# A change to a kernel

A Trainium2 kernel in raw Bass. Each change is traced through the code before it is run; then its result is given, and at the end why.

## The inputs

From the reference program:

~~~python
kernel_name = 'mk_perceiver_d1_seqx_r4_608c2c'
~~~

The reference program's inputs, by name, type and shape:

~~~text
x: float32 [64, 32, 256]
ctx_1024: float32 [64, 257, 256]
L0_xattn_Wq: float32 [256, 256]
L0_xattn_bq: float32 [256]
L0_xattn_Wk: float32 [256, 256]
L0_xattn_bk: float32 [256]
L0_xattn_Wv: float32 [256, 256]
L0_xattn_bv: float32 [256]
L0_xattn_Wo: float32 [256, 256]
L0_xattn_bo: float32 [256]
L0_attn_Wq: float32 [256, 256]
L0_attn_bq: float32 [256]
L0_attn_Wk: float32 [256, 256]
L0_attn_bk: float32 [256]
L0_attn_Wv: float32 [256, 256]
L0_attn_bv: float32 [256]
L0_attn_Wo: float32 [256, 256]
L0_attn_bo: float32 [256]
L0_ffn_Wr: float32 [8, 256]
L0_ffn_br: float32 [8]
L0_ffn_W1: float32 [8, 1024, 256]
L0_ffn_b1: float32 [8, 1024]
L0_ffn_W2: float32 [8, 256, 1024]
L0_ffn_b2: float32 [8, 256]
L0_ffn_gamma: float32 [256]
L0_ffn_beta: float32 [256]
~~~

## The kernel

This version passes the check below. Parts that the changes do not touch are left out, as marked.

~~~python
from contextlib import ExitStack
import numpy as np
import concourse.bass as bass
from concourse import mybir
P = 128
B, T, D, S = 64, 32, 256, 257
SP = S + 1
H, HD = 16, 16
TOK = B * T
NT = TOK // P
C = D // P
BLK = 4
NB = NT // BLK
HH = H // C
# ... lines 15 to 18 left out
SLOT = 256
NS = (2 * TOK + E * (SLOT - 1)) // SLOT
GF = 2
NG = FC // GF
# ... lines 23 to 34 left out
def build_consts():
# ... lines 36 to 42 left out
    cols["parity"] = np.stack([p // HD % 2 == 0, p // HD % 2 == 1], 1)
# ... lines 44 to 46 left out
    cols["steps"] = np.tile(SLOT * np.arange(TOK // SLOT), (P, 1))
# ... lines 48 to 52 left out
    for name, length, down, factor in (("k", S, True, 1.0), ("q", T, False, HD ** -0.5)):
        pos = np.arange(length, dtype=np.float32)
        scale = base[None, :] ** (pos[:, None] / np.float32(D))
        if down:
            scale = np.float32(1.0) / scale
        angle = pos[:, None] * inv_freq[None, :]
        pair = p % HD // 2
        cos = (np.cos(angle) * scale * factor)[:, pair].T
        sin = (np.sin(angle) * scale * factor)[:, pair].T * np.where(p % 2 == 0, 1.0, -1.0)[:, None]
# ... lines 62 to 73 left out
def perceiver(nc, x, ctx_t, ctx_last, w_x, w_a, bias_cols, bias_rows, w_r, b_r, w_e, b_2, consts, out):
    with ExitStack() as stack:
        def sb(name, shape, dt=F32):
            return stack.enter_context(nc.sbuf_tensor(name, shape, dt))
        def sem(name):
            return stack.enter_context(nc.semaphore(name))
        x_rows = nc.dram_tensor("x_rows", (NS * SLOT, D), F32, kind="Internal").ap()
        y_rows = nc.dram_tensor("y_rows", (NS * SLOT, D), F32, kind="Internal").ap()
# ... lines 82 to 89 left out
        xnrm = sb("xnrm", [P, BLK, D])
        stats = sb("stats", [P, BLK, 6])
        mv = sb("mv", [P, BLK, 2])
        rstd = sb("rstd", [P, BLK])
        vareps = sb("vareps", [P, BLK])
        nhalf = sb("nhalf", [P, BLK])
        bvb = sb("bvb", [P, 2, C, P])
        ocorr = sb("ocorr", [P, 2, D])
        ps = stack.enter_context(nc.psum_tensor("ps", [P, 8, 512], F32))
# ... lines 99 to 101 left out
        ident, delta, parity = const("ident"), const("delta"), const("parity")
# ... lines 103 to 118 left out
        zn, total = 2 * 2 * C * HH * 2 * T, NS * SLOT * D // P
        NZERO = (total + zn - 1) // zn
        NPOS = 32
        def wait_apart(eng, semaphore, value):
            value = value if isinstance(value, int) else eng.to_reg(value)
            eng.wait_ge(s_x0, 16)
            eng.wait_ge(semaphore, value)
        def ln_stats(v, tile_of, n):
            for t in range(BLK):
                nc.vector.bn_stats(stats[:, t, :], tile_of(t)).then_inc(s_st, 1)
            wait_apart(v, s_st, 8 * n + 4)
            for t in range(BLK):
                nc.vector.bn_aggr(mv[:, t, :], stats[:, t, :]).then_inc(s_st, 1)
        def ln_apply(v, tile_of, n):
            v.wait_ge(s_rstd, 2 * n + 2)
            for t in range(BLK):
                nc.vector.tensor_scalar(xnrm[:, t, :], tile_of(t), mv[:, t, 0:1], rstd[:, t:t + 1],
                                        ALU.subtract, ALU.mult).then_inc(s_xn, 1)
        def ln_rstd(g, n):
            wait_apart(g, s_st, 8 * n + 8)
            nc.gpsimd.tensor_scalar(vareps[:], mv[:, :, 1], LN_EPS, None, ALU.add).then_inc(s_rstd, 1)
            g.wait_ge(s_rstd, 2 * n + 1)
            nc.gpsimd.tensor_tensor(rstd[:], vareps[:], nhalf[:], ALU.pow).then_inc(s_rstd, 1)
        def transpose_block(pe, n):
            for t in range(BLK):
                pe.wait_ge(s_xn, 4 * n + t + 1)
                for c in range(C):
                    ins = nc.tensor.transpose(ps[:, c, t * P:(t + 1) * P], xnrm[:, t, c * P:(c + 1) * P], ident)
                    if t == BLK - 1:
                        ins.then_inc(s_tr, 1)
        late = ExitStack()
        xT = late.enter_context(nc.sbuf_tensor("xT", [P, C, BLK * P], F32))
# ... lines 151 to 156 stand in the diff
        q_hl = asb("q_hl", [P, 2, C, TOK], F32R)
        clast = asb("clast", [P, C, B])
        vlast = asb("vlast", [P, C, B])
        raw = asb("raw", [P, 2, C, SP])
        cx = asb("cx", [P, 2, 2, C, SP], F32R)
        kb = asb("kb", [P, 2, C, SP])
# ... lines 163 to 169 stand in the diff
        room = asb("room", [P, 4 * 4 * SP])
        qb, qc, qs, qw = (room[:, 1024 * i:1024 * (i + 1)].rearrange("p (c t) -> p c t", c=C) for i in range(4))
        pexp = room[:].rearrange("p (s g k) -> p s g k", s=4, g=4)
        negmax = asb("negmax", [P, 4, 4])
        rsum = asb("rsum", [P, 4, 4])
        rrec = asb("rrec", [P, 2, 2, 4])
        pt = asb("pt", [P, 2, 2, 512])
        dg = asb("dg", [P, 2, 4, 2, 2, T])
        f1 = asb("f1", [P, 2, C, T])
        f2 = asb("f2", [P, 2, C, T])
        f3 = asb("f3", [P, C, 2, T])
        f4 = asb("f4", [P, C, 2, T])
# ... lines 182 to 194 left out
        s_kadd = sem("s_kadd")
        s_khl = sem("s_khl")
# ... lines 197 to 207 left out
        s_fin = sem("s_fin")
        J0, J1 = 1, 14
        def has(j, u, k):
            return not isinstance(j, int) or 0 <= 4 * j + u + k < B
        def cross_steps(eng, step):
            for b in range(-6, 4 * J0):
                step(b // 4, b % 4)
            with eng.Fori(J0, J1) as j:
                for u in range(4):
                    step(j, u)
            for b in range(4 * J1, B):
                step(b // 4, b % 4)
        def nth(j, m, slots, per):
            return (4 // slots * j + m // slots + 1) * per
        a_.close()
# ... lines 223 to 231 stand in the diff
        bq4 = bsb("bq4", [P, C])
        kbd = bsb("kbd", [P, 2, C, HH, P])
        qst = bsb("qst", [P, 2, C, P])
        vst = bsb("vst", [P, 2, D])
        top_a = bsb("top_a", [P, 2, H, 8])
        top_b = bsb("top_b", [P, H, 8])
        left_a = bsb("left_a", [P, H, T])
        left_b = bsb("left_b", [P, H, T])
        kept = bsb("kept", [P, 2, H, T])
        rmax = bsb("rmax", [P, 2, H])
        shifted = bsb("shifted", [P, 2, H, T])
        pr = bsb("pr", [P, 2, H, T])
        prs = bsb("prs", [P, H])
        prr = bsb("prr", [P, H])
        prn = bsb("prn", [P, H, T])
        prt = bsb("prt", [P, 2, H, T])
        g1 = bsb("g1", [P, C, 4, T])
        at2 = bsb("at2", [P, 2, C, P])
        st2 = bsb("st2", [P, 8])
        xn2 = bsb("xn2", [P, 2, D])
        xt2 = bsb("xt2", [P, 2, C, P])
# ... lines 253 to 257 left out
        s_qkev = sem("s_qkev")
        s_v2 = sem("s_v2")
        s_v2ev = sem("s_v2ev")
        s_b0 = sem("s_b0")
        kq_in = [sem(f"kq_in{i}") for i in range(2)]
        v_in = [sem(f"v_in{i}") for i in range(2)]
        s_S2 = sem("s_S2")
        s_top = sem("s_top")
        s_kept = sem("s_kept")
# ... lines 267 to 274 stand in the diff
        s_st2 = sem("s_st2")
        s_rs2 = sem("s_rs2")
        s_xn2 = sem("s_xn2")
        s_tr2 = sem("s_tr2")
        s_xt2 = sem("s_xt2")
        s_rt = sem("s_rt")
        s_lg = sem("s_lg")
        x2n_in = [sem(f"x2n_in{i}") for i in range(2)]
        M0, M1 = 2, 6
        def has2(m, u, k):
            return not isinstance(m, int) or 0 <= 2 * m + u + k < NT
# ... lines 286 to 295 left out
        def blocks(eng, body):
            body(0)
            with eng.Fori(1, NB) as k:
                body(k)
        def ahead_blocks(eng, body):
            body(0)
            with eng.Fori(1, NB - 1) as k:
                body(k)
            body(NB - 1)
        def later(k):
            return not isinstance(k, int) or k > 0
        b_.close()
# ... lines 308 to 320 stand in the diff
        xhl = csb("xhl", [P, 2, 2, C, SLOT], F32R)
        hhl = csb("hhl", [P, NG, 2, GF, SLOT], F32R)
        bst = csb("bst", [P, 2, FC])
        ist = csb("ist", [P, 2], U32)
        b2s = csb("b2s", [E, D])
        room_at = [0]
        def small(shape):
            n = int(np.prod(shape[1:]))
# ... lines 329 to 335 left out
        rix = csb("rix", [P, NT, 8], U32)
# ... lines 337 to 347 left out
        over = small([P, E, TOK // SLOT])
# ... lines 349 to 353 left out
        eixu = csb("eixu", [P, NS], U32)
        posf = small([P, 2, NT])
        posu = csb("posu", [P, 2, NT], U32)
# ... lines 357 to 366 left out
        g_in = [sem(f"g_in{i}") for i in range(NB)]
# ... lines 368 to 394 left out
        def raw_part(slot, gr, w):
            rows = wraw[:, slot, 2 * D * GF * gr:2 * D * GF * (gr + 1)].rearrange("p (f w) -> p f w", f=GF)
            return rows[:, :, w * D:(w + 1) * D]
        def split_part(slot, part, gr, w):
            return whl[:, slot, part, GF * gr:GF * (gr + 1), w * D:(w + 1) * D]
# ... lines 400 to 408 left out
        stack.enter_context(late)
        block = stack.enter_context(nc.Block())
        @block.sync
        def _(sp):
            x_v = x.rearrange("(j p) c -> p j c", p=P)
            sp.dma_start(xs[:, 0:BLK], x_v[:, 0:BLK]).then_inc(s_x0, 16)
# ... lines 415 to 417 left out
            sp.dma_start(xs[:, BLK:NT], x_v[:, BLK:NT]).then_inc(s_load, 16)
# ... lines 419 to 433 left out
            def step(j, u):
                if has(j, u, 6):
                    m, slot = u + 6, (u + 6) % 2
                    if has(j, u, 4):
                        wait_apart(sp, s_split, 2 * (4 * j + u + 5))
                    sp.dma_start(raw[:, slot], ctx_t[ds(4 * j + m, 1)].rearrange("a p c s -> p (a c) s")).then_inc(ctx_in[slot], 16)
                if u % 2 == 1 and has(j, u, 0) and has(j, u, 4):
# ... lines 441 to 445 left out
            sp.wait_ge(zero_out, 16 * NZERO)
            fill_queries(0, 0)
            fill_queries(1, 2 * T)
            for b in range(-2, 4 * J0):
                step(b // 4, b % 4)
            with sp.Fori(J0, J1) as j:
                for u in range(4):
# ... lines 453 to 466 stand in the diff
                    slot = (u + 3) % 2
                    if has2(m, u, 1):
                        wait_apart(sp, s_S2, 2 * m + u + 2)
                    first = 256 * m + 128 * (u + 3)
                    sp.dma_start(qst[:, slot], qt_all[:, :, ds(first, P)]).then_inc(kq_in[slot], 16)
                    for h in range(HH):
                        rows = slice(HD * h, HD * (h + 1))
                        sp.dma_start(kbd[rows, slot, :, h, :], kt_all[rows, :, ds(first, P)]).then_inc(kq_in[slot], 16)
                if has2(m, u, 1):
                    slot = (u + 1) % 2
                    if has2(m, u, -1):
                        wait_apart(sp, s_pv2, 2 * m + u)
                    sp.dma_start(vst[:, slot], v_all[:, ds(2 * m + u + 1, 1), :].rearrange("p a d -> p (a d)")).then_inc(v_in[slot], 16)
                if has2(m, u, -1):
                    slot = (u + 1) % 2
                    wait_apart(sp, s_xn2, 2 * m + u)
                    sp.dma_start(x2n[:, ds(2 * m + u - 1, 1), :].rearrange("p a d -> p (a d)"), xn2[:, slot]).then_inc(x2n_in[slot], 16)
# ... lines 484 to 489 left out
            def step3(m, u):
                if has3(m, u, 3):
# ... lines 492 to 494 left out
                    sp.dma_start(xraw[:, slot], x_rows[ds(SLOT * (2 * m + u + 3), SLOT), :].rearrange("(a p) d -> p a d", p=P)).then_inc(x_in[slot], 16)
                if has3(m, u, -1):
                    slot = (u + 1) % 2
                    wait_apart(sp, s_yev, 2 * m + u)
                    sp.dma_start(y_rows[ds(SLOT * (2 * m + u - 1), SLOT), :].rearrange("(a p) d -> p a d", p=P), yst[:, slot]).then_inc(y_out[slot], 16)
            expert_steps(sp, step3)
            out_v = out.rearrange("(j p) c -> p j c", p=P)
            def store(k):
                wait_apart(sp, s_y, k + 1)
                sp.dma_start(out_v[:, ds(4 * k, 4), :], yo).then_inc(s_done, 16)
            blocks(sp, store)
            sp.wait_ge(s_done, 16 * NB)
        @block.gpsimd
        def _(g):
# ... lines 509 to 512 left out
            with g.Fori(1, NB) as k:
                ln_rstd(g, k)
            def step(j, u):
                if has(j, u, 2):
                    m, slot = u + 2, (u + 2) % 2
                    g.wait_ge(s_kev, 2 * (4 * j + m + 1))
                    if has(j, u, 0):
                        g.wait_ge(s_kw, 4 * j + u + 1)
                    nc.gpsimd.tensor_tensor(ks[:, slot], kb[:, slot], const("ksin").unsqueeze(1).to_broadcast([P, C, SP]),
                                            ALU.mult).then_inc(s_ks, 1)
                if u % 2 == 1 and has(j, u, 0):
# ... lines 524 to 526 left out
                    if has(j, u, -4):
                        g.wait_ge(s_L, pair - 1)
                    dl = delta.unsqueeze(1).unsqueeze(1).to_broadcast([P, 2, 4, T])
                    nc.gpsimd.tensor_tensor(dg[:, slot, :, 0].rearrange("p g b t -> p b g t"),
                                            pexp[:, u - 1:u + 1, :, S - 1:S].to_broadcast([P, 2, 4, T]), dl, ALU.mult).then_inc(s_dg, 1)
                    nc.gpsimd.tensor_tensor(dg[:, slot, :, 1].rearrange("p g b t -> p b g t"),
                                            rrec[:, slot].unsqueeze(3).to_broadcast([P, 2, 4, T]), dl, ALU.mult).then_inc(s_dg, 1)
                if u == 0 and has(j, u, 0):
                    g.wait_ge(s_set, 8)
                    g.wait_ge(s_xn, NT)
                    nc.gpsimd.tensor_tensor(xs[:, ds(j, 1), :].rearrange("p a d -> p (a d)"), xs[:, ds(j, 1), :].rearrange("p a d -> p (a d)"),
                                            ocorr[:, 0, :], ALU.add).then_inc(s_pset, 1)
                if has(j, u, 4):
                    m, slot = u + 4, (u + 4) % 2
                    wait_apart(g, ctx_in[slot], nth(j, m, 2, 16))
                    if has(j, u, 2):
                        g.wait_ge(s_V, 4 * j + u + 3)
                    nc.gpsimd.tensor_scalar(cx[:, slot, 0], raw[:, slot], 1.0, None, ALU.mult).then_inc(s_split, 1)
                    g.wait_ge(s_split, 2 * (4 * j + m) + 1)
                    nc.gpsimd.tensor_tensor(cx[:, slot, 1], raw[:, slot], cx[:, slot, 0].bitcast(F32), ALU.subtract).then_inc(s_split, 1)
            cross_steps(g, step)
            g.wait_ge(s_fin, B // 2)
            nc.gpsimd.memset(kbd[:], 0.0).then_inc(s_b0, 1)
            def block2(k):
                ln_rstd(g, k + NB)
                wait_apart(g, s_xn, 4 * (k + NB) + 4)
                rows = xs[:, ds(4 * k, 4), :]
# ... lines 554 to 559 stand in the diff
                    nc.gpsimd.tensor_scalar(st2[:, 2:3], st2[:, 1:2], LN_EPS, None, ALU.add).then_inc(s_rs2, 1)
                    g.wait_ge(s_rs2, 2 * n + 1)
                    nc.gpsimd.tensor_tensor(rstd[:, 0:1], st2[:, 2:3], nhalf[:, 0:1], ALU.pow).then_inc(s_rs2, 1)
                if has2(m, u, 1):
                    n, slot = 2 * m + u + 1, (u + 1) % 2
                    g.wait_ge(s_kept, 2 * n + 2)
                    if has2(m, u, -1):
                        g.wait_ge(s_e2, n - 1)
                    nc.gpsimd.tensor_tensor(shifted[:, slot], kept[:, slot], rmax[:, slot].unsqueeze(2).to_broadcast([P, H, T]),
                                            ALU.subtract).then_inc(s_sub, 1)
# ... lines 570 to 574 left out
            def scatter(n):
                if n < -1:
                    for t in range((n + 3) * NT // 2, (n + 4) * NT // 2):
                        for i in range(2):
                            nc.gpsimd.indirect_dma_start(x_rows, bass.IndirectOffsetOnAxis(posu[:, i, t:t + 1], 0), x2n[:, t, :], None).then_inc(rows_out, 16)
            def step3(m, u):
                n = 2 * m + u
                for q in range(NG):
# ... lines 583 to 592 left out
                    if has3(m, u, k):
                        slot = (u + k) % 2
                        g.wait_ge(s_w1hi, NG * (n + k) + gr + 1)
                        nc.gpsimd.tensor_tensor(split_part(slot, 1, gr, 0), raw_part(slot, gr, 0), split_part(slot, 0, gr, 0).bitcast(F32),
                                                ALU.subtract).then_inc(s_w1lo, 1)
# ... lines 598 to 600 left out
            for k in range(NB + 1):
                if k < NB:
                    for t in range(BLK * k, BLK * (k + 1)):
                        for i in range(2):
                            nc.gpsimd.indirect_dma_start(yg[:, i, t, :], None, y_rows, bass.IndirectOffsetOnAxis(posu[:, i, t:t + 1], 0)).then_inc(g_in[k], 16)
                if k:
                    ln_rstd(g, 2 * NB + k - 1)
        @block.scalar
        def _(act):
            act.wait_ge(s_first, 16 * NFIRST)
            def query_block(k):
                for c, done in enumerate((s_xta, s_xtd)):
                    act.wait_ge(s_tr, 2 * k + c + 1)
                    nc.scalar.copy(xT[:, c, :], ps[:, c, :]).then_inc(done, 1)
# ... lines 615 to 620 left out
            def step(j, u):
                if has(j, u, 0):
                    act.wait_ge(s_T, 2 * (4 * j + u) + 1)
                    if has(j, u, -2):
                        act.wait_ge(s_pv, 4 * j + u - 1)
                    nc.scalar.copy(pt[:, u % 2, 0], ps[:, 0, :]).then_inc(s_pt0, 1)
                if has(j, u, 1):
                    m, slot = u + 1, (u + 1) % 4
                    if has(j, u, -3):
# ... lines 630 to 636 left out
                if has(j, u, 3):
                    m, slot = u + 3, (u + 3) % 2
                    if has(j, u, 1):
                        act.wait_ge(s_kc, 4 * j + u + 2)
                        act.wait_ge(s_ks, 4 * j + u + 2)
                    for hf in range(C):
                        act.wait_ge(s_K, 2 * (4 * j + m) + hf + 1)
                        nc.scalar.activation(kb[:, slot, hf, :], ps[:, hf, 0:SP], ACT.Identity, bias=bcol[:, KX, hf:hf + 1]).then_inc(s_kev, 1)
                    act.wait_ge(s_V, 4 * j + m + 1)
                    if has(j, u, -1):
# ... lines 647 to 650 left out
            def block2(k):
                n = k + NB
                act.wait_ge(s_tr, 2 * n + 1)
                nc.scalar.copy(xT[:, 0, :], ps[:, 0, :]).then_inc(s_xta, 1)
                for i, (dst, bias, scale, hf) in enumerate(((qt_all, bq4, HD ** -0.5, 0), (qt_all, bq4, HD ** -0.5, 1),
                                                            (kt_all, bcol[:, KA], 1.0, 0), (kt_all, bcol[:, KA], 1.0, 1))):
                    act.wait_ge(s_qk, 4 * k + i + 1)
                    nc.scalar.activation(dst[:, hf, ds(512 * k, 512)], ps[:, (2, 3, 6, 7)[i], :], ACT.Identity, bias=bias[:, hf:hf + 1],
                                         scale=scale).then_inc(s_qkev, 1)
            blocks(act, block2)
# ... lines 661 to 666 stand in the diff
                    src = ps[:, 7, 0:D].rearrange("p (c t) -> p c t", c=C)
                    nc.scalar.copy(xt2[:, (u + 1) % 2], src).then_inc(s_xt2, 1)
                if has2(m, u, 1):
# ... lines 670 to 676 stand in the diff
            nc.scalar.activation(rexp, rdiff, ACT.Exp).then_inc(s_rexp, 1)
            def step3(m, u):
                n = 2 * m + u
                for q in range(NG):
                    k, gr = (q + SPLIT) // NG, (q + SPLIT) % NG
                    if has3(m, u, k):
                        slot = (u + k) % 2
                        if gr == 0:
# ... lines 685 to 689 left out
                    if has3(m, u, k):
# ... lines 691 to 698 left out
                        for f in range(GF):
                            src, bias = ps[:, gr % 2, f * SLOT:(f + 1) * SLOT], bst[:, slot, GF * gr + f:GF * gr + f + 1]
                            nc.scalar.activation(hhl[:, gr, 0, f], src, ACT.Relu, bias=bias)
                            nc.scalar.activation(h32[:, gr % 2, f], src, ACT.Relu, bias=bias).then_inc(s_relu, 1)
                    if q == 1 and has3(m, u, -1):
# ... lines 704 to 707 left out
                        nc.scalar.copy(yst[:, slot], ps[:, 4 + 2 * slot:6 + 2 * slot, 0:D]).then_inc(s_yev, 1)
# ... lines 709 to 715 left out
        def _(v):
# ... lines 717 to 721 left out
            def query_block(k):
                v.wait_ge(s_tr, 2 * k + 2)
                if isinstance(k, int) and k == 0:
# ... lines 725 to 728 left out
                    for w, src in ((wk_hl, wx[:, 1]), (wv_hl, wx[:, 2])):
                        nc.vector.tensor_tensor(w[:, 1], src, w[:, 0].bitcast(F32), ALU.subtract).then_inc(s_set, 1)
                    for i, col in enumerate((VX, VA)):
                        nc.vector.tensor_copy(bvb[:, i], bcol[:, col, :].unsqueeze(2).to_broadcast([P, C, P])).then_inc(s_set, 1)
                    v.wait_ge(s_load, 16 * NLOAD)
                if not isinstance(k, int) or k < NB - 1:
# ... lines 735 to 740 left out
                for dst, tab in ((qc, "qcos"), (qs, "qsin")):
                    nc.vector.tensor_tensor(by_pos(dst), by_pos(qb), const(tab).unsqueeze(1).to_broadcast([P, C * BLK * 4, T]),
                                            ALU.mult).then_inc(s_qd, 1)
# ... lines 744 to 746 left out
                nc.vector.tensor_tensor(by_latent(qb), by_pair(qc), by_pair(qw), ALU.add).then_inc(s_qd, 1)
# ... lines 748 to 750 left out
                nc.vector.tensor_tensor(q_hl[:, 1, :, ds(512 * k, 512)], qb, q_hl[:, 0, :, ds(512 * k, 512)].bitcast(F32),
                                        ALU.subtract).then_inc(s_qd, 1)
            ahead_blocks(v, query_block)
            v.wait_ge(s_corr_mm, 1)
            for i, row in enumerate((BOX, BOA)):
                nc.vector.tensor_tensor(ocorr[:, i, :], ps[:, 4, i * D:(i + 1) * D], brow[:, row, :], ALU.add).then_inc(s_set, 1)
            v.wait_ge(s_vlast_mm, 1)
            nc.vector.tensor_copy(vlast[:], ps[:, 5, 0:C * B].rearrange("p (c b) -> p c b", c=C)).then_inc(s_set, 1)
            def step(j, u):
                if u % 2 == 1 and has(j, u, 0):
                    pair, slot = 2 * j + u // 2, u // 2
                    v.wait_ge(s_exp, 4 * (4 * j + u + 1))
                    if has(j, u, -4):
                        v.wait_ge(s_dg, 2 * (pair - 1))
                    nc.vector.reciprocal(rrec[:, slot], rsum[:, u - 1:u + 1]).then_inc(s_rec, 1)
                if has(j, u, 0):
                    v.wait_ge(s_T, 2 * (4 * j + u) + 2)
                    if has(j, u, -2):
                        v.wait_ge(s_pv, 4 * j + u - 1)
                    nc.vector.tensor_copy(pt[:, u % 2, 1], ps[:, 1, :]).then_inc(s_pt1, 1)
                if has(j, u, 1):
                    m, slot = u + 1, (u + 1) % 4
                    if has(j, u, -3):
                        v.wait_ge(s_exp, 4 * (4 * j + u - 2))
                    for hf in range(C):
                        v.wait_ge(s_S, 2 * (4 * j + m) + hf + 1)
                        nc.vector.tensor_reduce(negmax[:, slot, 2 * hf:2 * hf + 2], ps[:, 3 + 2 * hf:5 + 2 * hf, 0:S], axis=AX,
                                                op=ALU.max, negate=True).then_inc(s_max, 1)
                if has(j, u, 2):
                    m, slot = u + 2, (u + 2) % 2
                    n = 4 * j + m
# ... lines 782 to 800 stand in the diff
                    sel = ps[:, 7, 256:512].rearrange("p (c w b t) -> p c w b t", c=C, w=2, b=2)
                    v.wait_ge(s_L, pair + 1)
                    nc.vector.tensor_scalar(f1[:].rearrange("p b c t -> p (b c) t"), both[:, :, :, 0, :].rearrange("p b c t -> p (b c) t"),
                                            parity[:, 0:1], None, ALU.mult).then_inc(s_f, 1)
                    nc.vector.tensor_tensor(f3[:], sel[:, :, 0], vlast[:, :, ds(4 * j + u - 1, 2)].unsqueeze(3).to_broadcast([P, C, 2, T]),
                                            ALU.mult).then_inc(s_f, 1)
                    v.wait_ge(s_f, 4 * pair + 1)
                    nc.vector.scalar_tensor_tensor(f2[:].rearrange("p b c t -> p (b c) t"), both[:, :, :, 1, :].rearrange("p b c t -> p (b c) t"),
                                                   parity[:, 1:2], f1[:].rearrange("p b c t -> p (b c) t"), ALU.mult, ALU.add).then_inc(s_f, 1)
                    v.wait_ge(s_f, 4 * pair + 3)
                    nc.vector.tensor_tensor(f4[:], f3[:], f2[:].rearrange("p b c t -> p c b t"), ALU.add).then_inc(s_f, 1)
                    v.wait_ge(s_f, 4 * pair + 4)
                    nc.vector.tensor_tensor(attn_t[:, :, ds(128 * j + 32 * (u - 1), 2 * T)].rearrange("p c (b t) -> p c b t", t=T), f4[:],
                                            sel[:, :, 1], ALU.mult).then_inc(s_fin, 1)
            cross_steps(v, step)
            v.wait_ge(s_pv, B)
            nc.vector.tensor_scalar(bq4[:], bcol[:, QA, :], HD ** -0.5, None, ALU.mult).then_inc(s_b0, 1)
            v.wait_ge(s_pset, 1 + NT)
            def add_and_norm(k):
                for t in range(BLK):
                    v.wait_ge(s_wo, 4 * k + t // 2 * 2 + 2)
                    nc.vector.tensor_tensor(tile_at(k)(t), ps[:, 4 + t // 2, t % 2 * D:(t % 2 + 1) * D], tile_at(k)(t), ALU.add).then_inc(s_x1, 1)
                wait_apart(v, s_x1, 4 * k + 4)
                ln_stats(v, tile_at(k), k + NB)
                ln_apply(v, tile_at(k), k + NB)
            add_and_norm(0)
            def block2(k):
                v.wait_ge(s_tr, 2 * (k + NB) + 2)
                nc.vector.tensor_copy(xT[:, 1, :], ps[:, 1, :]).then_inc(s_xtd, 1)
                if not isinstance(k, int) or k < NB - 1:
                    add_and_norm(k + 1)
                for i in range(2):
                    v.wait_ge(s_v2, 2 * k + i + 1)
                    nc.vector.tensor_copy(v_all[:, ds(4 * k + 2 * i, 2), :].rearrange("p a d -> p (a d)"), ps[:, 4 + i, :]).then_inc(s_v2ev, 1)
            ahead_blocks(v, block2)
            def step2(m, u):
                slot, nslot = u, (u + 1) % 2
                n = 2 * m + u
                scores = ps[:, nslot, :].rearrange("p (h k) -> p h k", h=H)
                def rank_pass(i):
                    if not has2(m, u, 1):
                        return
                    if i == 0:
                        wait_apart(v, s_S2, n + 2)
                    else:
                        wait_apart(v, s_top, 64 * (n + 1) + 16 * i)
                    for h in range(H):
                        if i == 0:
                            ins = nc.vector.max(top_a[:, nslot, h, :], scores[:, h, :])
                        elif i == 1:
                            ins = nc.vector.match_replace(left_a[:, h, :], top_a[:, nslot, h, :], scores[:, h, :], TAKEN)
                        elif i == 2:
                            ins = nc.vector.max(top_b[:, h, :], left_a[:, h, :])
                        else:
                            ins = nc.vector.match_replace(left_b[:, h, :], top_b[:, h, :], left_a[:, h, :], TAKEN)
                        ins.then_inc(s_top, 1)
                rank_pass(0)
                if has2(m, u, -2):
# ... lines 859 to 886 stand in the diff
                    nc.vector.tensor_tensor(row, ps[:, 6, 0:D], row, ALU.add).then_inc(s_x2, 1)
                    wait_apart(v, s_x2, n)
                    nc.vector.bn_stats(stats[:, 0, :], row).then_inc(s_st2, 1)
                    wait_apart(v, s_st2, 2 * n - 1)
                    nc.vector.bn_aggr(st2[:, 0:2], stats[:, 0, :]).then_inc(s_st2, 1)
                rank_pass(2)
                if has2(m, u, -1):
                    v.wait_ge(s_rs2, 2 * n)
                    if has2(m, u, -3):
                        v.wait_ge(x2n_in[nslot], nth2(m, u, -3, 16))
                        v.wait_ge(s_tr2, n - 2)
                    nc.vector.tensor_scalar(xn2[:, nslot], row, st2[:, 0:1], rstd[:, 0:1], ALU.subtract, ALU.mult).then_inc(s_xn2, 1)
                rank_pass(3)
                if has2(m, u, 1):
                    if has2(m, u, -1):
                        v.wait_ge(s_sub, n)
                    wait_apart(v, s_top, 64 * (n + 2))
                    nc.vector.scalar_tensor_tensor(kept[:, nslot], left_b[:], 0.1 * TAKEN, scores, ALU.is_lt, ALU.mult).then_inc(s_kept, 1)
# ... lines 905 to 912 left out
            nc.vector.tensor_tensor(rdiff, rank[:, :, 1], rank[:, :, 0], ALU.subtract).then_inc(s_r, 1)
# ... lines 914 to 916 left out
            nc.vector.tensor_scalar(rtmp, rexp, 1.0, None, ALU.add).then_inc(s_r, 1)
# ... lines 918 to 920 left out
            nc.vector.tensor_tensor(rwt[:, :, 1], rwt[:, :, 0], rexp, ALU.mult).then_inc(s_r, 1)
            for i in range(2):
                nc.vector.tensor_tensor(hot[:, i], const("iota").unsqueeze(1).to_broadcast([P, NT, E]),
                                        rixf[:, :, i:i + 1].to_broadcast([P, NT, E]), ALU.is_equal).then_inc(s_r, 1)
            v.wait_ge(s_r, 7)
            for i in range(2):
                nc.vector.tensor_tensor(hw[:, i], hot[:, i], rwt[:, :, i:i + 1].to_broadcast([P, NT, E]), ALU.mult).then_inc(s_r, 1)
            nc.vector.tensor_tensor(hsum, hot[:, 0], hot[:, 1], ALU.add).then_inc(s_r, 1)
            v.wait_ge(s_r, 9)
            nc.vector.tensor_tensor(rw, hw[:, 0], hw[:, 1], ALU.add).then_inc(s_r, 1)
# ... lines 931 to 939 left out
            for i in range(4):
                d, a, b = 1 << i, i % 2, (i + 1) % 2
                pos(nc.vector.tensor_copy(cnt[:, b, 0:d], cnt[:, a, 0:d]))
                pos(nc.vector.tensor_tensor(cnt[:, b, d:NT], cnt[:, a, d:NT], cnt[:, a, 0:NT - d], ALU.add))
            pos(nc.vector.tensor_tensor(over, cnt[:, 0, NT - 1:NT, :].rearrange("p a e -> p e a").to_broadcast([P, E, TOK // SLOT]),
                                        const("steps").unsqueeze(1).to_broadcast([P, E, TOK // SLOT]), ALU.is_gt))
            pos(nc.vector.tensor_reduce(tl, over, axis=AX, op=ALU.add))
            pos(nc.vector.tensor_copy(st8[:, 0], tl))
            for i in range(3):
                d, a, b = 1 << i, i % 2, (i + 1) % 2
                pos(nc.vector.tensor_copy(st8[:, b, 0:d], st8[:, a, 0:d]))
                pos(nc.vector.tensor_tensor(st8[:, b, d:E], st8[:, a, d:E], st8[:, a, 0:E - d], ALU.add))
            pos(nc.vector.tensor_tensor(start, st8[:, 1], tl, ALU.subtract))
            pos(nc.vector.tensor_tensor(below, start[:, 1:E].unsqueeze(1).to_broadcast([P, NS, E - 1]),
                                        const("slot_no").unsqueeze(2).to_broadcast([P, NS, E - 1]), ALU.is_le))
            pos(nc.vector.tensor_reduce(eix, below, axis=AX, op=ALU.add))
            pos(nc.vector.tensor_scalar(eix, eix, float(P), const("part"), ALU.mult, ALU.add))
            pos(nc.vector.tensor_copy(eixu[:], eix))
            pos(nc.vector.tensor_tensor(cnt[:, 1], cnt[:, 0], totals, ALU.subtract))
            pos(nc.vector.tensor_tensor(cnt[:, 0], cnt[:, 1], within, ALU.add))
            pos(nc.vector.tensor_scalar(st8[:, 0], start, float(SLOT), None, ALU.mult))
            pos(nc.vector.tensor_tensor(cnt[:, 1], cnt[:, 0], st8[:, 0:1].to_broadcast([P, NT, E]), ALU.add))
            for i in range(2):
                pos(nc.vector.tensor_tensor(hot[:, i], hot[:, i], cnt[:, 1], ALU.mult))
                pos(nc.vector.tensor_reduce(posf[:, i], hot[:, i], axis=AX, op=ALU.add))
            pos(nc.vector.tensor_copy(posu[:], posf))
            assert done[0] == NPOS
            def step3(m, u):
                n = 2 * m + u
                for q in range(NG):
# ... lines 970 to 975 left out
                    if has3(m, u, k):
# ... lines 977 to 986 left out
                        nc.vector.tensor_tensor(split_part(slot, 1, gr, 1), raw_part(slot, gr, 1), split_part(slot, 0, gr, 1).bitcast(F32),
                                                ALU.subtract).then_inc(s_w2lo, 1)
                    k, gr = (q + LAG) // NG, (q + LAG) % NG
                    if has3(m, u, k):
                        v.wait_ge(s_relu, FC * (n + k) + GF * (gr + 1))
                        nc.vector.tensor_tensor(hhl[:, gr, 1], h32[:, gr % 2], hhl[:, gr, 0].bitcast(F32), ALU.subtract).then_inc(s_hlo, 1)
                    if q == 2 and has3(m, u, 2):
                        v.wait_ge(s_xhi, n + 3)
                        nc.vector.tensor_tensor(xhl[:, u, 1].rearrange("p c t -> p (c t)"), ps[:, 2, :],
                                                xhl[:, u, 0].rearrange("p c t -> p (c t)").bitcast(F32), ALU.subtract).then_inc(s_xlo, 1)
            expert_steps(v, step3)
            for q in range(NB):
# ... lines 999 to 1001 left out
            for q in range(NT // 2):
                v.wait_ge(s_acc0, q + 1)
                pair = x2n[:, 2 * q:2 * q + 2, :].rearrange("p a d -> p (a d)")
                nc.vector.tensor_tensor(pair, ps[:, 4 + q % 4, :], pair, ALU.add).then_inc(s_acc1, 1)
            nc.vector.tensor_tensor(xs[:], xs[:], brow[:, BETA, :].unsqueeze(1).to_broadcast([P, NT, D]), ALU.add).then_inc(s_beta, 1)
            v.wait_ge(s_beta, 1)
            for k in range(NB):
                tile_of = lambda t: x2n[:, 4 * k + t, :]
                v.wait_ge(s_acc1, 2 * k + 2)
                v.wait_ge(g_in[k], 16 * 2 * BLK)
                for i in range(2):
                    for t in range(BLK):
                        if i:
                            v.wait_ge(s_comb, 2 * BLK * k + t + 1)
                        nc.vector.scalar_tensor_tensor(tile_of(t), yg[:, i, 4 * k + t, :], rwt[:, 4 * k + t, i:i + 1], tile_of(t),
                                                       ALU.mult, ALU.add).then_inc(s_comb, 1)
                v.wait_ge(s_comb, 2 * BLK * (k + 1))
                ln_stats(v, tile_of, 2 * NB + k)
                ln_apply(v, tile_of, 2 * NB + k)
                v.wait_ge(s_xn, 4 * (2 * NB + k) + 4)
                nc.vector.tensor_tensor(xnrm[:], xnrm[:], brow[:, GAMMA, :].unsqueeze(1).to_broadcast([P, BLK, D]), ALU.mult).then_inc(s_yy, 1)
# ... lines 1023 to 1025 left out
                nc.vector.tensor_tensor(yo, xnrm[:], xs[:, 4 * k:4 * k + 4, :], ALU.add).then_inc(s_y, 1)
        @block.tensor
        def _(pe):
            pe.wait_ge(s_first, 16 * NFIRST)
            def query_block(k):
# ... lines 1031 to 1035 left out
                for hf in range(C):
                    for c in range(C):
                        ins = nc.tensor.matmul(ps[:, 2 + hf, :], wx[:, 0, c, hf * P:(hf + 1) * P], xT[:, c, :], start=c == 0, stop=c == C - 1)
# ... lines 1039 to 1046 left out
            for hf in range(C):
                for c in range(C):
                    ins = nc.tensor.matmul(ps[:, 5, hf * B:(hf + 1) * B], wx[:, 2, c, hf * P:(hf + 1) * P], clast[:, c, :],
                                           start=c == 0, stop=c == C - 1)
            ins.then_inc(s_vlast_mm, 1)
            pe.wait_ge(s_qb, 2 * NB)
# ... lines 1053 to 1058 left out
            def step(j, u):
                if has(j, u, 0):
                    pe.wait_ge(s_exp, 4 * (4 * j + u + 1))
                    if has(j, u, 2):
# ... lines 1063 to 1067 left out
                if has(j, u, 1):
                    m = u + 1
                    pair, slot = (m % 4) // 2, m % 2
                    pe.wait_ge(s_khl, 2 * (4 * j + m + 1))
                    if m % 2 == 0:
                        pe.wait_ge(qbd_in[pair], (j + m // 4 + 1) * 16 * HH)
                    for g in range(4):
                        hf, gl = g // 2, g % 2
                        ins = split_product(ps[:, 3 + g, 0:SP],
                                            lambda a, c: qbd[:, pair, a, hf].rearrange("p h x -> p (h x)")[:, 8 * T * gl + slot:8 * T * (gl + 1):2],
                                            lambda b, c: khl[:, slot, b, hf, :], 1)
                        if gl == 1:
                            ins.then_inc(s_S, 1)
                if has(j, u, 0):
# ... lines 1082 to 1085 left out
                    if u % 2 == 0 and has(j, u, -1):
                        pe.wait_ge(s_fin, 2 * j + u // 2)
# ... lines 1088 to 1104 left out
                if has(j, u, 3):
                    m, slot = u + 3, (u + 3) % 2
                    if has(j, u, 2) and not has(j, u, 0):
                        pe.wait_ge(s_kev, 2 * (4 * j + m))
                    pe.wait_ge(s_split, 2 * (4 * j + m + 1))
                    for hf in range(C):
                        split_product(ps[:, hf, 0:SP], lambda a, c: wk_hl[:, a, c, hf * P:(hf + 1) * P],
                                      lambda b, c: cx[:, slot, b, c, :], C).then_inc(s_K, 1)
                    if has(j, u, 2):
# ... lines 1114 to 1119 left out
            pe.wait_ge(s_fin, B // 2)
            def project_out(k, values_read=None):
                if values_read is not None:
                    pe.wait_ge(s_v2ev, values_read)
                pe.wait_ge(ast_in, 16 * (k + 1))
                for t in range(BLK):
                    for c in range(C):
                        ins = nc.tensor.matmul(ps[:, 4 + t // 2, t % 2 * D:(t % 2 + 1) * D], ast[:, c, t * P:(t + 1) * P], wx[:, 3, c, :],
# ... lines 1128 to 1130 left out
            def block2(k):
                n = k + NB
                transpose_block(pe, n)
                if not isinstance(k, int) or k < NB - 1:
# ... lines 1135 to 1137 left out
                if later(k):
                    pe.wait_ge(s_qkev, 4 * k)
                for i in range(4):
                    w, hf = i // 2, i % 2
                    for c in range(C):
                        ins = nc.tensor.matmul(ps[:, (2, 3, 6, 7)[i], :], wa[:, w, c, hf * P:(hf + 1) * P], xT[:, c, :],
                                               start=c == 0, stop=c == C - 1)
                    ins.then_inc(s_qk, 1)
                if not isinstance(k, int) or k < NB - 1:
                    pe.wait_ge(s_x1, 4 * k + 8)
                for t in range(BLK):
                    for c in range(C):
                        ins = nc.tensor.matmul(ps[:, 4 + t // 2, t % 2 * D:(t % 2 + 1) * D], xT[:, c, t * P:(t + 1) * P], wa[:, 2, c, :],
                                               start=c == 0, stop=c == C - 1)
                    if t % 2:
                        ins.then_inc(s_v2, 1)
            ahead_blocks(pe, block2)
            pe.wait_ge(s_v2ev, 2 * NB)
            pe.wait_ge(s_qkev, 4 * NB)
            def step2(m, u):
# ... lines 1158 to 1164 stand in the diff
                        ins = nc.tensor.matmul(ps[:, 6, 0:D], at2[:, nslot, c, :], wa[:, 3, c, :], start=c == 0, stop=c == C - 1)
                    ins.then_inc(s_wo2, 1)
                if has2(m, u, 2):
                    slot = u
                    pe.wait_ge(kq_in[slot], nth2(m, u, 2, 16 * (HH + 1)))
                    if has2(m, u, 0):
                        pe.wait_ge(s_kept, 2 * n + 2)
                    for b in range(4):
                        for hf in range(C):
                            ins = nc.tensor.matmul(ps[32 * b:32 * b + 32, slot, hf * 256:(hf + 1) * 256], qst[:, slot, hf, 32 * b:32 * b + 32],
                                                   kbd[:, slot, hf, :, 32 * b:32 * b + 32], start=True, stop=True)
                    ins.then_inc(s_S2, 1)
                if has2(m, u, 0):
# ... lines 1178 to 1184 stand in the diff
                                ins = nc.tensor.matmul(ps[32 * i:32 * i + 32, 2 + b, hf * 64:hf * 64 + 64],
                                                       vst[32 * b:32 * b + 32, u, hf * P + 32 * i:hf * P + 32 * i + 32],
                                                       prt[32 * b:32 * b + 32, u, HH * hf + 2 * i:HH * hf + 2 * i + 2, :],
                                                       start=True, stop=True)
                    ins.then_inc(s_pv2, 1)
                if has2(m, u, -1):
                    pe.wait_ge(s_xn2, n)
                    if has2(m, u, -2):
# ... lines 1193 to 1206 left out
            nc.tensor.matmul(ps[:, 3, 0:NT * E], const("before"), hs, start=True, stop=True)
            nc.tensor.matmul(ps[:, 3, NT * E:2 * NT * E], const("ones"), hs, start=True, stop=True).then_inc(s_cnt, 1)
            pe.wait_ge(s_pos, NPOS)
            def step3(m, u):
                n = 2 * m + u
                for q in range(NG):
                    k, gr = (q + LAG) // NG, (q + LAG) % NG
                    if has3(m, u, k):
# ... lines 1215 to 1218 left out
                        if gr >= 2 or has3(m, u, k - 1):
                            pe.wait_ge(s_relu, GF * (at - 1))
                        for f in range(GF):
                            ins = split_product(ps[:, gr % 2, f * SLOT:(f + 1) * SLOT],
                                                lambda a, c: whl[:, slot, a, GF * gr + f, c * P:(c + 1) * P],
                                                lambda b, c: xhl[:, slot, b, c, :], C)
                        ins.then_inc(s_w1, 1)
                    if q == 2 and has3(m, u, 2):
# ... lines 1227 to 1229 left out
                        for c in range(C):
                            for t in range(2):
                                ins = nc.tensor.transpose(ps[:, 2, c * SLOT + t * P:c * SLOT + (t + 1) * P], xraw[:, u, t, c * P:(c + 1) * P], ident)
                        ins.then_inc(s_xtr, 1)
                    if has3(m, u, 0):
# ... lines 1235 to 1238 left out
                        for t in range(2):
                            terms = [(a, b, f) for f in range(GF) for a, b in ((0, 0), (0, 1), (1, 0))]
                            for i, (a, b, f) in enumerate(terms):
                                ins = nc.tensor.matmul(ps[:, 4 + 2 * u + t, 0:D], hhl[:, q, a, f, t * P:(t + 1) * P], whl[:, u, b, GF * q + f, D:2 * D],
# ... lines 1243 to 1258 left out
def kernel(**inputs):
# ... lines 1260 to 1264 left out
    ctx = a["ctx_1024"].transpose(0, 2, 1).reshape(B, C, P, S).transpose(0, 2, 1, 3)
    arrays = {
        "x": a["x"].reshape(TOK, D),
        "ctx_t": np.pad(ctx, ((0, 0), (0, 0), (0, 0), (0, SP - S))),
# ... lines 1269 to 1287 left out
    return run(nc, [arrays], core_ids=[0]).results[0]["out_dram"].reshape(B, T, D)
~~~

## The check

Each version is built for the chip and then run in the instruction-level simulator with its race detector on. The run must end, and the outputs must be finite and agree with the reference within bounds. A version can fail by a data race, a semaphore race, a deadlock, NaN or inf, wrong values, a read of memory that it has not written, or a refusal by the build. The simulator fills memory that was never written with NaN and refuses most reads of bytes that still belong to an earlier tile.

## Change 1, to the kernel above

~~~diff
--- before.py
+++ after.py
@@ -151,6 +151,7 @@
         a_ = ExitStack()
         def asb(name, shape, dt=F32):
             return a_.enter_context(nc.sbuf_tensor(name, shape, dt))
+        ast = late.enter_context(nc.sbuf_tensor("ast", [P, C, BLK * P], F32))
         attn_t = late.enter_context(nc.sbuf_tensor("attn_t", [P, C, TOK], F32))
         wk_hl = asb("wk_hl", [P, 2, C, D], F32R)
         wv_hl = asb("wv_hl", [P, 2, C, D], F32R)
@@ -163,7 +164,6 @@
         kc = asb("kc", [P, 2, C, SP])
         ks = asb("ks", [P, 2, C, SP])
         kw = asb("kw", [P, 2, C, SP])
-        kt = asb("kt", [P, 2, C, SP])
         khl = asb("khl", [P, 2, 2, C, SP], F32R)
         vv = asb("vv", [P, 4, 2, D])
         qbd = asb("qbd", [P, 2, 2, C, HH, 2 * T], F32R)
@@ -223,9 +223,8 @@
         b_ = ExitStack()
         def bsb(name, shape, dt=F32):
             return b_.enter_context(nc.sbuf_tensor(name, shape, dt))
-        x2n = bsb("x2n", [P, NT, D])
+        x2n = attn_t[:].rearrange("p c t -> p (c t)").rearrange("p (a d) -> p a d", a=NT)
         logits = bsb("logits", [P, NT, E])
-        ast = bsb("ast", [P, C, BLK * P])
         qt_all = bsb("qt_all", [P, C, TOK])
         kt_all = bsb("kt_all", [P, C, TOK])
         v_all = bsb("v_all", [P, NT, D])
@@ -267,8 +266,10 @@
         s_sub = sem("s_sub")
         s_e2 = sem("s_e2")
         s_red = sem("s_red")
+        s_prn = sem("s_prn")
         s_prt = sem("s_prt")
         s_pv2 = sem("s_pv2")
+        s_g1 = sem("s_g1")
         s_g = sem("s_g")
         s_wo2 = sem("s_wo2")
         s_x2 = sem("s_x2")
@@ -308,13 +309,11 @@
         c_ = ExitStack()
         def csb(name, shape, dt=F32):
             return c_.enter_context(nc.sbuf_tensor(name, shape, dt))
-        x2n_ = csb("x2n_c", [P, NT, D])
         logits_ = csb("logits_c", [P, NT, E])
-        flat = attn_t[:].rearrange("p c t -> p (c t)")
-        h32 = flat[:, 0:1024].rearrange("p (r f t) -> p r f t", r=2, f=GF)
-        yst = flat[:, 1024:2048].rearrange("p (s a d) -> p s a d", s=2, a=2)
-        xraw = flat[:, 2048:3072].rearrange("p (s a d) -> p s a d", s=2, a=2)
-        yo = flat[:, 3072:4096].rearrange("p (a d) -> p a d", a=BLK)
+        h32 = csb("h32", [P, 2, GF, SLOT])
+        yst = csb("yst", [P, 2, 2, D])
+        xraw = ast[:].rearrange("p c t -> p (c t)").rearrange("p (s a d) -> p s a d", s=2, a=2)
+        yo = xT[:].rearrange("p c t -> p (c t)").rearrange("p (a d) -> p a d", a=BLK)
         wraw = csb("wraw", [P, 2, WROW])
         yg = wraw[:].rearrange("p s w -> p (s w)")[:, 0:2 * NT * D].rearrange("p (i t d) -> p i t d", i=2, t=NT)
         whl = csb("whl", [P, 2, 2, FC, 2 * D], F32R)
@@ -453,14 +452,16 @@
                     step(j, u)
             for b in range(4 * J1, B):
                 step(b // 4, b % 4)
-            sp.wait_ge(s_fin, B // 2)
             def stage(k):
                 if later(k):
+                    sp.wait_ge(s_fin, B // 2)
                     wait_apart(sp, s_wo, 4 * k)
+                else:
+                    sp.wait_ge(s_fin, B // 2 // NB)
                 sp.dma_start(ast[:], attn_t[:, :, ds(512 * k, 512)]).then_inc(ast_in, 16)
             blocks(sp, stage)
-            sp.wait_ge(s_v2ev, 2 * NB)
-            sp.wait_ge(s_qkev, 4 * NB)
+            sp.wait_ge(s_v2ev, 2)
+            sp.wait_ge(s_qkev, 4)
             sp.wait_ge(s_b0, 2)
             def step2(m, u):
                 if has2(m, u, 3):
@@ -554,6 +555,12 @@
                 nc.gpsimd.tensor_tensor(rows, rows, ocorr[:, 1, :].unsqueeze(1).to_broadcast([P, BLK, D]), ALU.add).then_inc(s_corr2, 1)
             blocks(g, block2)
             def step2(m, u):
+                if has2(m, u, 0):
+                    n = 2 * m + u
+                    g.wait_ge(s_red, 2 * n + 2)
+                    if has2(m, u, -1):
+                        g.wait_ge(s_prt, n)
+                    nc.gpsimd.tensor_tensor(prn[:], pr[:, u], prr[:].unsqueeze(2).to_broadcast([P, H, T]), ALU.mult).then_inc(s_prn, 1)
                 if has2(m, u, -1):
                     n = 2 * m + u - 1
                     wait_apart(g, s_st2, 2 * n + 2)
@@ -661,6 +668,11 @@
             def step2(m, u):
                 if has2(m, u, -1):
                     n = 2 * m + u - 1
+                    act.wait_ge(s_pv2, n + 1)
+                    if has2(m, u, -2):
+                        act.wait_ge(s_g, 2 * n)
+                    for hf in range(C):
+                        nc.scalar.activation(g1[:, hf], ps[:, 2:6, hf * 64:hf * 64 + T], ACT.Copy, scale=parity[:, 0:1]).then_inc(s_g1, 1)
                     act.wait_ge(s_tr2, n + 1)
                     if has2(m, u, -3):
                         act.wait_ge(s_rt, n - 1)
@@ -670,7 +682,7 @@
                     n, slot = 2 * m + u + 1, (u + 1) % 2
                     act.wait_ge(s_sub, n + 1)
                     if has2(m, u, -1):
-                        act.wait_ge(s_red, 3 * (n - 1))
+                        act.wait_ge(s_prn, n - 1)
                     nc.scalar.activation(pr[:, slot], shifted[:, slot], ACT.Exp).then_inc(s_e2, 1)
             self_steps(act, step2)
             act.wait_ge(s_r, 1)
@@ -782,19 +794,19 @@
                     v.wait_ge(s_kev, 2 * (n + 1))
                     nc.vector.tensor_tensor(kc[:, slot], kb[:, slot], const("kcos").unsqueeze(1).to_broadcast([P, C, SP]),
                                             ALU.mult).then_inc(s_kc, 1)
+                    if has(j, u, 0):
+                        wait_apart(v, s_khl, 2 * (4 * j + u + 1))
                     wait_apart(v, s_ks, n + 1)
                     nc.vector.stream_shuffle(kw[:, slot], ks[:, slot], [i ^ 1 for i in range(32)]).then_inc(s_kw, 1)
                     v.wait_ge(s_kw, n + 1)
                     v.wait_ge(s_kc, n + 1)
-                    if has(j, u, 0):
-                        v.wait_ge(s_khl, 2 * (4 * j + u + 1))
-                    nc.vector.tensor_tensor(kt[:, slot], kc[:, slot], kw[:, slot], ALU.add).then_inc(s_kadd, 1)
+                    nc.vector.tensor_tensor(kw[:, slot], kc[:, slot], kw[:, slot], ALU.add).then_inc(s_kadd, 1)
                     v.wait_ge(s_kadd, n + 1)
                     if has(j, u, 0):
                         v.wait_ge(s_S, 2 * (4 * j + u + 1))
-                    nc.vector.tensor_copy(khl[:, slot, 0], kt[:, slot]).then_inc(s_khl, 1)
+                    nc.vector.tensor_copy(khl[:, slot, 0], kw[:, slot]).then_inc(s_khl, 1)
                     v.wait_ge(s_khl, 2 * n + 1)
-                    nc.vector.tensor_tensor(khl[:, slot, 1], kt[:, slot], khl[:, slot, 0].bitcast(F32), ALU.subtract).then_inc(s_khl, 1)
+                    nc.vector.tensor_tensor(khl[:, slot, 1], kw[:, slot], khl[:, slot, 0].bitcast(F32), ALU.subtract).then_inc(s_khl, 1)
                 if u % 2 == 1 and has(j, u, 0):
                     pair = 2 * j + u // 2
                     both = ps[:, 7, 0:256].rearrange("p (b c r t) -> p b c r t", b=2, c=C, r=2)
@@ -859,28 +871,24 @@
                     v.wait_ge(s_rt, n - 1)
                     nc.vector.tensor_tensor(logits[:, ds(n - 2, 1), :].rearrange("p a e -> p (a e)"), ps[:, 6, D:D + E], br[:], ALU.add).then_inc(s_lg, 1)
                 if has2(m, u, -1):
-                    v.wait_ge(s_pv2, n)
                     if has2(m, u, -3):
                         v.wait_ge(s_wo2, n - 2)
                     for hf in range(C):
-                        nc.vector.tensor_scalar(g1[:, hf], ps[:, 2:6, hf * 64:hf * 64 + T], parity[:, 0:1], None, ALU.mult).then_inc(s_g, 1)
-                    for hf in range(C):
-                        v.wait_ge(s_g, 4 * n - 3 + hf)
+                        v.wait_ge(s_g1, 2 * n - 1 + hf)
                         nc.vector.scalar_tensor_tensor(at2[:, nslot, hf].rearrange("p (b t) -> p b t", t=T),
                                                        ps[:, 2:6, hf * 64 + T:hf * 64 + 2 * T], parity[:, 1:2], g1[:, hf],
                                                        ALU.mult, ALU.add).then_inc(s_g, 1)
                 if has2(m, u, 0):
                     wait_apart(v, s_e2, n + 1)
                     nc.vector.tensor_reduce(prs[:], pr[:, slot], axis=AX, op=ALU.add).then_inc(s_red, 1)
-                    v.wait_ge(s_red, 3 * n + 1)
+                    v.wait_ge(s_red, 2 * n + 1)
                     nc.vector.reciprocal(prr[:], prs[:]).then_inc(s_red, 1)
-                    v.wait_ge(s_red, 3 * n + 2)
-                    nc.vector.tensor_tensor(prn[:], pr[:, slot], prr[:].unsqueeze(2).to_broadcast([P, H, T]), ALU.mult).then_inc(s_red, 1)
+                rank_pass(1)
+                if has2(m, u, 0):
                     if has2(m, u, -2):
                         v.wait_ge(s_pv2, n - 1)
-                    v.wait_ge(s_red, 3 * n + 3)
+                    v.wait_ge(s_prn, n + 1)
                     nc.vector.transpose(prt[:, slot].rearrange("p h k -> p (h k)"), prn[:].rearrange("p h k -> p (h k)")).then_inc(s_prt, 1)
-                rank_pass(1)
                 if has2(m, u, -1):
                     row = xs[:, ds(n - 1, 1), :].rearrange("p a d -> p (a d)")
                     v.wait_ge(s_wo2, n)
@@ -1158,7 +1166,7 @@
                 n = 2 * m + u
                 nslot = (u + 1) % 2
                 if has2(m, u, -1):
-                    pe.wait_ge(s_g, 4 * n)
+                    pe.wait_ge(s_g, 2 * n)
                     if has2(m, u, -2):
                         pe.wait_ge(s_lg, n - 1)
                     for c in range(C):
@@ -1178,7 +1186,7 @@
                     wait_apart(pe, s_prt, n + 1)
                     wait_apart(pe, v_in[u], nth2(m, u, 0, 16))
                     if has2(m, u, -1):
-                        wait_apart(pe, s_g, 4 * n)
+                        wait_apart(pe, s_g, 2 * n)
                     for hf in range(C):
                         for i in range(4):
                             for b in range(4):
~~~

### Trace

1. The diff, in order.
 - `ast` moves from `b_` to `late`.
 - `kt` goes; `kw` takes its role.
 - `x2n` becomes a view of `attn_t`.
 - `s_prn` and `s_g1` are added.
 - `x2n_c` goes. `h32` and `yst` become own tensors, `xraw` views `ast`, and `yo` views `xT`.
 - SP: `stage(0)` waits for `s_fin` 8, and two waits before `step2` shrink to 2 and 4.
 - GpSimd takes the `prn` multiply; ScalarE takes the `g1` products.
 - The exp guard becomes `s_prn`.
 - Vector: `s_khl` wait moved, in-place add, `s_red` 2 per tile, `s_g` 2 per tile, `rank_pass(1)` moved.
 - PE: two waits become `s_g` 2n.

2. Space. In the cross phase `ast` adds 4096 B and `kt` frees 2·2·258·4 = 4128 B. The `b_` phase loses 16 KiB + 4 KiB and gains 4 KiB outside. The `c_` phase loses 16 KiB, gains 8 KiB and carries 4 KiB. Nothing grows.

3. View shapes. `attn_t` has 2·2048 = 4096 floats = 16·256 for `x2n`. `ast` and `xT` have 1024 = 2·2·256 and 4·256. `logits` is now the first tensor of `b_` and `logits_c` the first of `c_`, so the two keep one address.

4. Does `b_` land on live `a_` data after the shift? `bq4` is at 512 + 3·16384 = 49664, inside `cx` (46112 to 54368). Vector writes it after `v.wait_ge(s_pv, B)`. The Trainium skill's TensorE page says matmuls complete in program order, so all `cx` reads are over. `kbd` (about 49.7 to 66.1 thousand) covers `cx`, `kb`, `kc` and `ks`. Its memset follows `s_fin` 32, after vector's last use and the PE reads it waited on. `qt_all` and `v_all` are filled in `block2`, behind PE's `s_fin` 32.

5. `stage(0)`: pair p writes 64 columns from 128j + 32(u−1). Pair 7 (j=3, u=3) ends at column 512. `s_fin` ≥ 8 therefore covers `attn_t[:, :, 0:512]`, and later vector writes are to other columns. `ast` lies in nobody's earlier space. Trips k=1..3 wait for `s_fin` 32 and `s_wo` 4k, which covers the reads of `ast`.

6. SP's shortened waits. At n=−3 and −2 it loads tiles 0 and 1 from columns 0:256, which block 0 wrote (`s_qkev` 4). At n=−1, tile 2 waits for `s_S2` ≥ 1, and PE issues that only after `s_v2ev` 8 and `s_qkev` 16. `v_all` tiles 0 and 1 lie in block 0, covered by `s_v2ev` 2; later tiles are behind `s_S2`. `kbd` zeros are covered by `s_b0` 2.

7. `x2n` over `attn_t`: the first write waits for `s_xn2` 1. Vector reaches it after `add_and_norm(3)`, which needs `s_wo`, which needs `ast_in` 64. All stage reads have landed. The former users of this area in the expert phase have moved away.
 - `xraw` is loaded from `x_rows`, which depends on scatters after the routing, long after the last projection.
 - `yo` is written at the end, when the printed uses of `xT` are over.
 - `h32` and `yst` lie over `qt_all`, whose loads PE awaited through `kq_in`.
 - The omitted loads of the `c_` buffers cannot be judged.

8. `kw`: for n=2 (j=0, u=0) the shuffle rewrites slot 0, last read by the low-part subtract of n=0. The moved wait is `s_khl` 2·(0+1) = 2, which is that subtract. In the middle, n=30 waits for 2·29 = 58, which is tile 28's second increment. The add reads and writes the same addresses of `kw`, element for element, in an op with no two-port mode. `s_kadd` n+1 precedes the copy. GpSimd's `s_kw` still counts shuffles only, and it writes `ks`, not `kw`.

9. `prn`: `s_red` is 2 after tile 0 and 2n+2 after tile n, matching GpSimd's wait; vector's 2n+1 lies between. Vector transposes after `s_prn` n+1, so `prr` cannot be rewritten under GpSimd. GpSimd rewrites `prn` after `s_prt` n. The exp of tile n' over `pr[:, slot]` needs tile n'−2 multiplied: count n'−1, as written; vector's own read precedes it through `s_red`. All operands are SBUF, which GpSimd may read.

10. Does that exchange lock up? GpSimd in step n waits first for `s_red` 2n+2, which needs `s_e2` n+1 from ScalarE's step n−1, which needs `s_sub` n+1 from GpSimd's step n−1. Then vector gets `s_prn`, PE gets `s_prt`, and later `s_st2`, `s_rs2` and `s_xn2` follow. Each link points back. At n=15 the guards `has2(...,1)` drop out; at n=16 the −1 parts run.

11. `g1`: ScalarE in step n waits for `s_pv2` n, issued by PE in step n−1. Its reuse wait, 2(n−1), matches two `s_g` per tile. Vector waits for 2n−1 and 2n, the first and second half of tile n−1. PE's `s_g` 2n therefore covers both vector reads and, through `s_g1`, both ScalarE reads before banks 2 to 5 are rewritten. The dropped `s_pv2` wait of vector is implied by `s_g1`. `ACT.Copy` with a [P,1] scale and no bias pointer is an affine that the skill's ScalarE page allows.

12. Can ScalarE and vector be in one bank? After the first activation, `s_g1` = 2n−1 lets vector read columns T:2T of `ps[:, 2:6]` while ScalarE reads 64:64+T of the same banks. The skill's PSUM page says colliding reads of two engines in one bank and quadrant raise an error on silicon. Both are reads, of disjoint columns, and neither changes a byte. Under the check's own terms, a race between two reads holds only if its bank rule extends to them. The printed lines do not settle that, so this remains the one open exposure.

13. `rank_pass(1)` now precedes the transpose. It touches `left_a`, `top_a` and the `nslot` bank, and waits for `s_top` 64(n+1)+16. Nothing in it uses `prn` or `prt`, and GpSimd works meanwhile.

14. Weighing: counts, aliases and operands agree throughout. The riskiest new access by bytes is `x2n` over `attn_t`, closed by `ast_in` 64 before `s_xn2` can rise. The residual risk is the read-with-read overlap in banks 2 to 5, which would come out as a bank conflict if it is counted. The forecast is a pass with that reservation.

Verdict before the run: it passes the check (chance of passing: 66 in 100).

### Result

The version failed with a data race.

~~~text
PsumBankConflict: PSUM bank conflict (core 0): DVE READ(ps) and the earlier Activation READ(ps) both use PSUM bank 2, partitions 0-31, and nothing orders them: the earlier instruction is Activation instruction #552 and engine DVE is only synchronized with Activation instructions through #551.
Prior Instruction I-2102 : ACT Activation out=[dt.float32@g1_set+128:[[256, 128], [1, 128]]] in=[dt.float32@ps_set+1088:[[4096, 128], [512, 4], [1, 32]], 0, dt.float32@cst_set+416:[[1294, 128], [1, 1]], 0] func=ActivationFunctionType.Copy  update:S[s_g1]++1
Current Instruction I-3678 : DVE TensorScalarPtr wait:S[s_g1]>=1 out=[dt.float32@at2_set:[[512, 128], [1, 128]]] in=[dt.float32@ps_set+1056:[[4096, 128], [512, 4], [1, 32]], dt.float32@cst_set+417:[[1294, 128], [1, 1]], dt.float32@g1_set:[[256, 128], [1, 128]]] op0=AluOpType.mult reverse0=False op1=AluOpType.add reverse1=False apply_transpose=False is_tensor_scalar_addr=False is_scalar_tensor_tensor=True is_tensor_tensor_scan=False negate_second_output=False  update:S[s_g]++1
~~~

## Trying a fix

Step 12: the second `g1` activation (ACT #552, `ps_set+1088`) is unordered with DVE's first `at2` read (`ps_set+1056`, `S[s_g1]>=1`) in bank 2. Counts through #551 exclude it, so vector's first read needs both increments, 2n.

~~~diff
--- before.py
+++ after.py
@@ -875,5 +875,5 @@
                         v.wait_ge(s_wo2, n - 2)
                     for hf in range(C):
-                        v.wait_ge(s_g1, 2 * n - 1 + hf)
+                        v.wait_ge(s_g1, 2 * n)
                         nc.vector.scalar_tensor_tensor(at2[:, nslot, hf].rearrange("p (b t) -> p b t", t=T),
                                                        ps[:, 2:6, hf * 64 + T:hf * 64 + 2 * T], parity[:, 1:2], g1[:, hf],
~~~

Tile n-1 raises `s_g1` to 2n, so both ScalarE reads of banks 2 to 5 end before either vector read. The next tile's activations wait for `s_pv2`, behind PE's `s_g` 2n. Neither activation waits for vector's current products, so no cycle forms. No space or count changes. The remaining risk is later code the stopped run never reached, chiefly left-out loads and users of `xT`, `ast` and the moved buffers. Chance of passing: 80 in 100.

The patched version passed the check.

The run confirms that waiting for both `s_g1` increments orders the bank reads and that no later fault fails the check; the patched version was not run on a chip. The patch cures the fault and keeps `g1` on ScalarE. It gives up only the overlap of vector's first `at2` product with the second activation. The same wait at hf=1 is redundant but harmless. The forecast's left-out lines remain unseen.

## Why change 1 failed

The deciding rule is in the message and in the Trainium skill's PSUM page: two engines may not access one bank and quadrant at once, reads against reads and disjoint columns included. Before the change, Vector made both sets of reads itself, behind its `s_pv2` wait, so no second engine was reading there.

A chip would be harmed if the accesses overlap: that page measured ScalarE-read with VectorE-read raising `PSUM_COLLISION`, mostly with wrong data. This kernel on a chip: not run.

The trace in hindsight. Step 12 found the exact pair and then left it open: "Both are reads, of disjoint columns, and neither changes a byte", followed by "The printed lines do not settle that". The skill's PSUM page settles it for the chip. The check's printed list names a data race, and the message shows that the check counts this read-with-read overlap as one. Only the absence of a wait had to be shown, and the per-half threshold, `2 * n - 1 + hf` in the code, shows it at hf=0.

Step 11 checked that threshold for the data in `g1` and for PE's later writes, and left to step 12 what ScalarE still reads in banks 2 to 5 when Vector starts. Step 14 then ranked the `x2n` alias as the riskiest new access by bytes and forecast a pass with a reservation, although the bank overlap was its own "one open exposure". The counts in steps 8, 9 and 11 hold on recounting, and the patched version passed without touching the aliases or the other counts.

To carry over. When part of a Vector sequence over PSUM moves to ScalarE, check that the accesses of the two engines to any one bank and quadrant are ordered, reads of disjoint columns included, and not just those that hand over data.
